# Residual tiles h + x formed by an accumulating DMA into an eight-slot ring, with the load, store and statistics semaphores rearranged

A Trainium2 kernel in raw Bass, reviewed for correctness before it was run.

## The reference

~~~python
import numpy as np
import jax
import jax.numpy as jnp
def _softmax(x, axis=-1):
    return jax.nn.softmax(x, axis=axis)
def _gelu(x):
    return jax.nn.gelu(x, approximate=True)
def _silu(x):
    return jax.nn.silu(x)
def _sigmoid(x):
    return jax.nn.sigmoid(x)
def _layernorm(x, axis=-1, eps=1e-05):
    m = jnp.mean(x, axis=axis, keepdims=True)
    v = jnp.var(x, axis=axis, keepdims=True)
    return (x - m) / jnp.sqrt(v + eps)
def _scatter_add(tgt, idx, src, axis=0):
    return tgt.at[idx].add(src)
def _segment_sum(src, seg, n):
    return jax.ops.segment_sum(src, seg, n)
kernel_name = 'mk_adaln_ffn_d1_seqx_r2_c5e9a0'
def setup_inputs(seed: int=0):
    np.random.seed(seed)
    _w = jnp.asarray
    def _rec_inputs():
        import jax
        import jax.numpy as jnp
        _rk = jax.random.key(seed)
        x = -0.000125 + 0.9999 * jax.random.normal(jax.random.fold_in(_rk, 1), (8, 512, 2048), jnp.float32)
        _lenS = 512 - jax.random.randint(jax.random.fold_in(_rk, 7), (8,), 0, max(1, 512 // 4) + 1, jnp.int32)
        _lenS2 = 512 - jax.random.randint(jax.random.fold_in(_rk, 8), (8,), 0, max(1, 512 // 4) + 1, jnp.int32)
        itok_B_6_15 = jax.random.randint(jax.random.fold_in(_rk, 11), (8,), 6, 16, jnp.int32)
        return (x, itok_B_6_15)
    x, itok_B_6_15 = _rec_inputs()
    def _L0_cond_setup():
        import jax, jax.numpy as jnp
        import numpy as np
        B, S, D_IN, D_OUT = (4, 1024, 2048, 2048)
        RANK, MAX_LORAS = (16, 32)
        key = jax.random.key(seed)
        ks = jax.random.split(key, 6)
        x = jax.random.normal(ks[0], (B, S, D_IN), dtype=jnp.float32)
        adapter_ids = jax.random.randint(ks[1], (B,), 0, MAX_LORAS)
        base_weight = jax.random.normal(ks[2], (D_OUT, D_IN), dtype=jnp.float32) * D_IN ** (-0.5)
        base_bias = jax.random.normal(ks[3], (D_OUT,), dtype=jnp.float32) * 0.01
        lora_A_w = jax.random.normal(ks[4], (MAX_LORAS, RANK, D_IN), dtype=jnp.float32) * D_IN ** (-0.5)
        lora_B_w = jax.random.normal(ks[5], (MAX_LORAS, D_OUT, RANK), dtype=jnp.float32) * RANK ** (-0.5)
        return {'x': x, 'adapter_ids': adapter_ids, 'base_weight': base_weight, 'base_bias': base_bias, 'lora_A_w': lora_A_w, 'lora_B_w': lora_B_w}
    _L0_cond_all = _L0_cond_setup()
    _L0_cond_in = {k: v for k, v in _L0_cond_all.items() if k in ('base_weight', 'base_bias', 'lora_A_w', 'lora_B_w')}
    del _L0_cond_all
    def _L0_ffn_setup():
        import jax, jax.numpy as jnp
        import numpy as np
        HID, BOT, RDIM, NSLOT, K, VB = (2048, 64, 48, 512, 8, 128)
        TAU_LOW, TAU_HIGH, EARLY_EXIT = (0.5, 2.0, 0.05)
        def _uncertainty(h, Wu1, bu1, Wu2, bu2):
            var = jnp.var(h, axis=-1)
            log_var = jnp.log1p(var)
            norm_var = log_var / (jnp.mean(log_var) + 1e-06)
            learned = (jax.nn.gelu(h @ Wu1.T + bu1) @ Wu2.T + bu2)[..., 0]
            return jnp.clip(norm_var * 0.5 + jax.nn.sigmoid(learned) * 2.5, 0.0, 5.0)
        key = jax.random.key(seed)
        ks = jax.random.split(key, 12)
        B, S = (2, 1024)
        return {'hidden_states': jax.random.normal(ks[0], (B, S, HID), dtype=jnp.float32), 'Wq': jax.random.normal(ks[1], (BOT, HID), dtype=jnp.float32) / np.sqrt(HID), 'Wr': jax.random.normal(ks[2], (RDIM, BOT), dtype=jnp.float32) / np.sqrt(BOT), 'aux_keys': jax.random.normal(ks[3], (NSLOT, BOT), dtype=jnp.float32) * 0.01, 'aux_values': jax.random.normal(ks[4], (NSLOT, HID), dtype=jnp.float32) * 0.02, 'Wvd': jax.random.normal(ks[5], (VB, HID), dtype=jnp.float32) * 0.1 / np.sqrt(HID), 'Wvu': jax.random.normal(ks[6], (HID, VB), dtype=jnp.float32) * 0.1 / np.sqrt(VB), 'Wu1': jax.random.normal(ks[7], (HID // 4, HID), dtype=jnp.float32) / np.sqrt(HID), 'bu1': jnp.zeros((HID // 4,), dtype=jnp.float32), 'Wu2': jax.random.normal(ks[8], (1, HID // 4), dtype=jnp.float32) * 0.01, 'bu2': jnp.zeros((1,), dtype=jnp.float32), 'gate_w1': jnp.float32(0.5), 'gate_bias': jnp.float32(-1.0), 'log_rel': jnp.zeros((NSLOT,), dtype=jnp.float32)}
    _L0_ffn_all = _L0_ffn_setup()
    _L0_ffn_in = {k: v for k, v in _L0_ffn_all.items() if k in ('Wq', 'Wr', 'aux_keys', 'aux_values', 'Wvd', 'Wvu', 'Wu1', 'bu1', 'Wu2', 'bu2', 'gate_w1', 'gate_bias', 'log_rel')}
    del _L0_ffn_all
    return {'x': x, 'itok_B_6_15': itok_B_6_15, 'L0_cond_base_weight': _L0_cond_in['base_weight'], 'L0_cond_base_bias': _L0_cond_in['base_bias'], 'L0_cond_lora_A_w': _L0_cond_in['lora_A_w'], 'L0_cond_lora_B_w': _L0_cond_in['lora_B_w'], 'L0_ffn_Wq': _L0_ffn_in['Wq'], 'L0_ffn_Wr': _L0_ffn_in['Wr'], 'L0_ffn_aux_keys': _L0_ffn_in['aux_keys'], 'L0_ffn_aux_values': _L0_ffn_in['aux_values'], 'L0_ffn_Wvd': _L0_ffn_in['Wvd'], 'L0_ffn_Wvu': _L0_ffn_in['Wvu'], 'L0_ffn_Wu1': _L0_ffn_in['Wu1'], 'L0_ffn_bu1': _L0_ffn_in['bu1'], 'L0_ffn_Wu2': _L0_ffn_in['Wu2'], 'L0_ffn_bu2': _L0_ffn_in['bu2'], 'L0_ffn_gate_w1': _L0_ffn_in['gate_w1'], 'L0_ffn_gate_bias': _L0_ffn_in['gate_bias'], 'L0_ffn_log_rel': _L0_ffn_in['log_rel']}
def reference(x, itok_B_6_15, L0_cond_base_weight, L0_cond_base_bias, L0_cond_lora_A_w, L0_cond_lora_B_w, L0_ffn_Wq, L0_ffn_Wr, L0_ffn_aux_keys, L0_ffn_aux_values, L0_ffn_Wvd, L0_ffn_Wvu, L0_ffn_Wu1, L0_ffn_bu1, L0_ffn_Wu2, L0_ffn_bu2, L0_ffn_gate_w1, L0_ffn_gate_bias, L0_ffn_log_rel):
    import jax
    import jax.numpy as jnp
    def _L0_cond_ref(x, adapter_ids, base_weight, base_bias, lora_A_w, lora_B_w):
        import jax, jax.numpy as jnp
        import numpy as np
        B, S, D_IN, D_OUT = (4, 1024, 2048, 2048)
        RANK, MAX_LORAS = (16, 32)
        result = jnp.einsum('bsd,od->bso', x, base_weight) + base_bias
        A = lora_A_w[adapter_ids]
        Bw = lora_B_w[adapter_ids]
        h = jnp.einsum('bsd,brd->bsr', x, A)
        lora_out = jnp.einsum('bsr,bor->bso', h, Bw)
        result = result + lora_out
        return result.astype(x.dtype)
    def _L0_ffn_ref(hidden_states, Wq, Wr, aux_keys, aux_values, Wvd, Wvu, Wu1, bu1, Wu2, bu2, gate_w1, gate_bias, log_rel):
        import jax, jax.numpy as jnp
        import numpy as np
        HID, BOT, RDIM, NSLOT, K, VB = (2048, 64, 48, 512, 8, 128)
        TAU_LOW, TAU_HIGH, EARLY_EXIT = (0.5, 2.0, 0.05)
        def _uncertainty(h, Wu1, bu1, Wu2, bu2):
            var = jnp.var(h, axis=-1)
            log_var = jnp.log1p(var)
            norm_var = log_var / (jnp.mean(log_var) + 1e-06)
            learned = (jax.nn.gelu(h @ Wu1.T + bu1) @ Wu2.T + bu2)[..., 0]
            return jnp.clip(norm_var * 0.5 + jax.nn.sigmoid(learned) * 2.5, 0.0, 5.0)
        query = hidden_states @ Wq.T
        rq = query @ Wr.T
        rk = aux_keys @ Wr.T
        router_scores = jnp.einsum('bsr,nr->bsn', rq, rk) / np.sqrt(RDIM) + log_rel
        top_scores, top_idx = jax.lax.top_k(router_scores, K)
        sel_keys = aux_keys[top_idx]
        attn = jnp.einsum('bsd,bskd->bsk', query, sel_keys) / np.sqrt(BOT) + log_rel[top_idx]
        w = jax.nn.softmax(attn, axis=-1)
        sel_vals = aux_values[top_idx]
        aux_out = jnp.einsum('bsk,bskh->bsh', w, sel_vals)
        aux_out = aux_out @ Wvd.T @ Wvu.T
        u = _uncertainty(hidden_states, Wu1, bu1, Wu2, bu2)
        u_norm = jnp.clip((u - TAU_LOW) / (TAU_HIGH - TAU_LOW), 0.0, 1.0)
        gate = jax.nn.sigmoid(gate_w1 * u_norm + gate_bias)
        gate = jnp.where(gate < EARLY_EXIT, 0.0, gate)
        return hidden_states + gate[..., None] * aux_out
    x = x + _L0_ffn_ref(_L0_cond_ref(x, itok_B_6_15, L0_cond_base_weight, L0_cond_base_bias, L0_cond_lora_A_w, L0_cond_lora_B_w), L0_ffn_Wq, L0_ffn_Wr, L0_ffn_aux_keys, L0_ffn_aux_values, L0_ffn_Wvd, L0_ffn_Wvu, L0_ffn_Wu1, L0_ffn_bu1, L0_ffn_Wu2, L0_ffn_bu2, L0_ffn_gate_w1, L0_ffn_gate_bias, L0_ffn_log_rel)
    return x
_drawn_inputs = setup_inputs
def setup_inputs(seed=0):
    import zlib
    import numpy as np
    out = dict(_drawn_inputs(seed))
    spreads = {'L0_ffn_bu1': (0.0, 2.0), 'L0_ffn_log_rel': (0.0, 2.0)}
    factors = {'L0_cond_base_bias': 8.0,
     'L0_ffn_Wq': 45.416,
     'L0_ffn_Wr': 50.331,
     'L0_ffn_aux_keys': 44.678,
     'L0_ffn_aux_values': 44.659,
     'L0_ffn_Wvd': 44.582,
     'L0_ffn_Wvu': 44.754,
     'L0_ffn_Wu1': 64.0,
     'L0_ffn_Wu2': 64.0}
    for name, (base, spread) in spreads.items():
        noise = np.random.default_rng([zlib.crc32(name.encode()), seed]).standard_normal(out[name].shape)
        drawn = base * np.exp(spread * noise) if base else spread * noise
        out[name] = jnp.asarray(drawn.astype(out[name].dtype))
    for name, factor in factors.items():
        out[name] = (out[name] * factor).astype(out[name].dtype)
    return out
~~~

## The kernel before

This version passed the check below.

Parts that the change does not touch are left out, as marked.

~~~python
import concourse.bass as bass
from concourse import mybir
from contextlib import ExitStack
P = 128
D = 2048
KT = D // P
NB = 8
S = 512
TT = S // P
RANK = 16
KL = 6 * RANK
BOT = 64
RDIM = 48
SLOTS = 512
VB = 128
FU = D // 4
FT = FU // P
NTOK = NB * S
HT = KT // 2
WT = HT * P
NPAIR = NB // 2
NPROD = 7
PAIR = NPROD * HT
TILES = NPAIR * PAIR
NX = 12
NXR = 8
NW = 3
NWR = 3
NST = 3
NBANK = 4
CHOSEN = 1.0e30
GROUP = 32
GROUPS = P // GROUP
M1, M2, M6, M7, M4, M5, M3 = range(NPROD)
H_PRODUCTS = (M2, M4, M5, M3)
# ... lines 36 to 55 left out
):
    f32 = mybir.dt.float32
    f32r = mybir.dt.float32r
    ALU = mybir.AluOpType
    ACT = mybir.ActivationFunctionType
    AX = mybir.AxisListType
    ADD, SUB, MULT = ALU.add, ALU.subtract, ALU.mult
    a7_dram = nc.dram_tensor("a7_dram", (TT, P, SLOTS), f32, kind="Internal").ap()
    r_dram = nc.dram_tensor("r_dram", (KT, P, 2, S), f32, kind="Internal").ap()
    h_dram = nc.dram_tensor("h_dram", (NB, KT, P, S), f32, kind="Internal").ap()
    s2_dram = nc.dram_tensor("s2_dram", (HT, P, S), f32, kind="Internal").ap()
    t_dram = nc.dram_tensor("t_dram", (3, HT, P, WT), f32, kind="Internal").ap()
    T1, T3, T4 = range(3)
    ctx = ExitStack()
    with ctx:
        def sem(name):
            return ctx.enter_context(nc.semaphore(name))
# ... lines 73 to 91 left out
        K = 1024
# ... lines 93 to 191 left out
        bank = [ctx.enter_context(nc.psum_tensor(f"bank{i}", [P, 512], f32)) for i in range(8)]
# ... lines 193 to 268 left out
        h_used = sem("h_used")
        u_done = sem("u_done")
        gelu_ready = sem("gelu_ready")
        acc_step = sem("acc_step")
        learned_done = sem("learned_done")
        tanh_ready = sem("tanh_ready")
        gate_step = sem("gate_step")
        mstep = sem("mstep")
        ln_ready = sem("ln_ready")
        mean_done = sem("mean_done")
        qb_ready = sem("qb_ready")
        qt_ready = sem("qt_ready")
        qf_ready = sem("qf_ready")
        qh_ready = sem("qh_ready")
        qab_ready = sem("qab_ready")
        sc_done = sem("sc_done")
        at_done = sem("at_done")
        sel_step = sem("sel_step")
        msk_step = sem("msk_step")
        exp_ready = sem("exp_ready")
        rsum_ready = sem("rsum_ready")
        wgt_ready = sem("wgt_ready")
        wt_done = sem("wt_done")
        wth_ready = sem("wth_ready")
        wtl_ready = sem("wtl_ready")
        z_done = sem("z_done")
        zh_ready = sem("zh_ready")
        zl_ready = sem("zl_ready")
        aux_done = sem("aux_done")
        r_ready = sem("r_ready")
        out_ready = sem("out_ready")
        step_out = [sem(f"step_out{i}") for i in range(4)]
        r67_in = [sem(f"r67_in{i}") for i in range(4)]
        ev_ready = sem("ev_ready")
        last6_ready = sem("last6_ready")
        pool6_ready = sem("pool6_ready")
        first_hi = sem("first_hi")
        first_lo = sem("first_lo")
        gated_act = sem("gated_act")
        last7_ready = sem("last7_ready")
        last_out = sem("last_out")
        SEL_STEPS = 2
        MSK_STEPS = 2
        GATE_STEPS = 8
        FOLD_STEPS = 2
        ACC_STEPS = FT + 2
# ... lines 315 to 326 left out
        PREP_AT = {1: (0,), 2: (1,), 3: (2,), 5: (3,), 7: (4, 5, 6, 7)}
# ... lines 328 to 341 left out
        W_PLACE = {(kind, g): n for n, (_, _, kind, g) in enumerate(entries)}
        def w_raw(kind, g):
            return wraw[:, W_PLACE[kind, g] % NWR, :]
        def wait_w(eng, kind, g):
            n = W_PLACE[kind, g]
            eng.wait_ge(w_in[n % NWR], 16 * (n // NWR + 1))
        MADE = {M7: ("t3", T3), M4: ("t4", T4)}
        def is_stored(n):
            kind, g = entries[n][2:4]
            return kind == "tile" and g < PAIR and tile_of(g)[1] in (M7, M4)
        def wait_stored(eng, kind, g):
            n = W_PLACE[kind, g]
            eng.wait_ge(t3_moved[n % NWR], 16 + 16 * sum(is_stored(i) for i in range(n % NWR, n + 1, NWR)))
        def wait_all_stored(eng):
            for place in range(NWR):
                eng.wait_ge(t3_moved[place], 16 + 16 * sum(is_stored(i) for i in range(place, len(entries), NWR)))
        def t_count(what, o):
            order = [(g, 0, "t1", i) for g, i in T1_AT.items()] + [(g, 1, "t2", i) for g, i in T2_AT.items()] \
# ... lines 360 to 363 left out
        FIRST_X = (("x12", 1), ("a21", 0), ("a21", 1), ("a21", 3), ("x12", 4), ("x12", 4), ("x12", 6), ("a21", 7))
# ... lines 365 to 376 left out
        X_PLACE = {e: n for n, e in enumerate(x_entries)}
        OPERAND = {"x11": M1, "x12": M2, "x22s": M6, "x22": M4, "x22b": M5, "x12s": M3}
        SOURCE = {M1: "x11", M2: "x12", M6: "x22s", M4: "x22", M5: "x22b", M3: "x12s"}
        def x_raw(name, p, k):
            return xraw[:, X_PLACE[name, p, k] % NXR, :]
        def wait_x(eng, name, p, k):
            n = X_PLACE[name, p, k]
            eng.wait_ge(xr_in[n % NXR], 16 * (n // NXR + 1))
        def wait_x_used(eng, i):
            n, k = i // HT, i % HT
            if k == HT - 1:
                eng.wait_ge(main_done, (n + 1) * HT)
            else:
                eng.wait_ge(x_used, n * (HT - 1) + k + 1)
        def prepared(p, q):
            return (p, q + 1) if q < M3 else (p + 1, M1)
        B_SPLIT = {(M1, 5): 0, (M2, 2): 1, (M7, 6): 2, (M4, 2): 3, (M4, 6): 4, (M5, 2): 5, (M5, 6): 6, (M3, 2): 7}
# ... lines 394 to 396 left out
        def b_chunk(p, q, o):
            return 8 * p + 2 * H_PRODUCTS.index(q) + o // 4
        def stored(eng, done):
            for i in range(NST):
                eng.wait_ge(h_out[i], 16 * ((done - i + NST - 1) // NST))
        STATS_AT = {(M1, 3): -2, (M1, 5): -1}
        def segment(p, q):
# ... lines 404 to 413 left out
        LAST = (NPAIR - 1) * PAIR
        VALUES_AT = {LAST + M7 * HT + i: i for i in range(KT)}
        def values_count(i):
            return i + 1 + 1 + (i >= 4)
        STEPS = NB * KT
        SCORE_AT = {2: 0, 5: 1, 8: 2, 11: 3}
        MASK_AT = {3: 0, 6: 1, 9: 2, 12: 3}
        NORM_AT = {4: 0, 7: 1, 10: 2, 13: 3}
        TURN_AT = {5: 0, 8: 1, 11: 2, 14: 3}
        Z_AT = {9: 0, 15: 1}
        NPRE = 2 * KT
        NAUX = STEPS - NPRE
        def aux_of(step):
            return step - NPRE if step >= NPRE else None
        EARLY = NB - 1
        SEQ = []
        for b in range(NB - 1):
            SEQ += [(b, t) for t in range(TT)] + ([(EARLY, b)] if b < TT else [])
        POS = {bt: n for n, bt in enumerate(SEQ)}
        QSEQ = [0, EARLY] + list(range(1, NB - 1))
        QPOS = {b: n for n, b in enumerate(QSEQ)}
# ... lines 435 to 443 left out
        BY_DVE = 9
# ... lines 445 to 450 left out
            if b < NB - 2:
                return aux_bank
            if b == NB - 2 and o in (6, 7):
                return u_ps[o - 6]
            if b == NB - 2:
                return (q_ps, aux_bank)[o % 2] if o < BY_DVE else (u_ps[2], u_ps[3])[(o - BY_DVE) % 2]
            return (s_ps, wz_ps, aux_bank, u_ps[3], u_ps[0], u_ps[1], u_ps[2], q_ps)[o % 8]
        def evacuated(j):
            return r_x[:, j, :] if j < 4 else r_h[:, j - 4, :]
        block = ctx.enter_context(nc.Block())
        @block.sync
        def _(sp):
            def adapter(b):
                return sp.value_load(ids_sb[0:1, bass.ds(b, 1)], min_val=0, max_val=lora_a.shape[0] - 1)
            def load_w(n):
                when, _, kind, g = entries[n]
                if n >= NWR:
                    _, _, old, og = entries[n - NWR]
                    if old == "tile":
# ... lines 470 to 549 left out
            def load_h(m):
                c, k = m // KT, m % KT
                if m == 0:
                    sp.wait_ge(v_ready, HT * NPAIR)
                    sp.wait_ge(h_ready, h_index(NPAIR - 1, M5, HT - 1) + 1)
                wait(sp, hl_ready, m - 3)
                if k == 0 and c % 2 == 0:
                    stored(sp, 4 * HT * (c // 2 + 1))
                sp.dma_start(hraw[:, m % 4, :], h_dram[c, k]).then_inc(hr_in[m % 4], 16)
            def load_r(n):
                if n < NPRE:
                    b, o = NB - 1 - n // KT, n % KT
                else:
                    b, o = (n - NPRE) // KT, n % KT
                if n == 0:
                    sp.wait_ge(main_done, TILES - 1)
                    stored(sp, h_index(NPAIR - 1, M5, HT - 1) + 1)
                if n == KT:
                    stored(sp, 4 * HT * NPAIR)
                wait(sp, r_ready, n - 3)
                sp.dma_start(r_x[:, n % 4, :], x[b, o]).then_inc(rxh_in[n % 4], 16)
                if 4 <= n < NPRE + 4:
                    sp.wait_ge(step_out[n % 4], 16 * (n // 4))
                elif n >= NPRE + 4:
                    sp.wait_ge(out_ready, n - 4 - NPRE + 1)
                sp.dma_start(r_h[:, n % 4, :], h_dram[b, o]).then_inc(rxh_in[n % 4], 16)
            def load_last(k):
                if k < KT - 1:
                    sp.wait_ge(h_used, (NB - 1) * KT + k + 1)
                else:
                    sp.wait_ge(u_done, NB * FT)
                if k == 0:
                    for i in range(4):
                        sp.wait_ge(step_out[i], 16 * NPRE // 4)
                sp.dma_start(r67[k][:], r_dram[k]).then_inc(r67_in[k // 4], 16)
            sp.dma_start(ids_sb[:], ids).then_inc(ids_in, 16)
            load_first(0)
# ... lines 587 to 658 left out
                    sp.dma_start(fac[96:97, :], log_rel).then_inc(keys_in, 16)
            while nw < len(entries):
                load_w(nw)
                nw += 1
            def load_a7(t):
                sp.wait_ge(wt_done, (NB - 2) * TT + t + 1)
                if t == 0:
                    sp.wait_ge(a7_out, 16 * TT)
                sp.dma_start(att[:, t, :], a7_dram[t]).then_inc(a7_in, 16)
            load_r(0)
            load_r(1)
            for step in range(STEPS):
                if step + 4 < STEPS:
                    load_h(step + 4)
                if step + 2 < STEPS:
                    load_r(step + 2)
                if step >= (NB - 1) * KT + 3:
                    load_last(step - (NB - 1) * KT - 3)
                if step - (NB - 1) * KT in (7, 10, 13):
                    load_a7((step - (NB - 1) * KT - 7) // 3)
            load_a7(TT - 1)
            for k in range(KT - 3, KT):
                load_last(k)
            def store6(o):
                if o < BY_DVE:
# ... lines 684 to 694 left out
            for i in range(4):
                sp.wait_ge(step_out[i], 16 * STEPS // 4)
            sp.wait_ge(last_out, 16 * 2 * KT)
        @block.gpsimd
        def _(pool):
# ... lines 700 to 717 left out
            def make_s2(p, k):
                wait_x(pool, "x22s", p, k)
                pool.wait_ge(s3_ready, HT * p + k + 1)
                tile = x_raw("x22s", p, k)
                pool.tensor_tensor(tile, tile, v_t[:, k, :], ADD).then_inc(s2_ready, 1)
            def make_s1(p, k):
                wait_x(pool, "b21", p, k)
                wait_x(pool, "x22b", p, k)
                tile = x_raw("x22b", p, k)
                pool.tensor_tensor(tile, tile, x_raw("b21", p, k), ADD).then_inc(s1_ready, 1)
            def make_s4(p, k):
                wait_x(pool, "x12s", p, k)
# ... lines 730 to 747 left out
                    pool.memset(g_b[BOT:P, :].bitcast(f32), 0.0).then_inc(consts, 1)
                    pool.wait_ge(consts, 5)
                    pool.memset(k_b[BOT:P, :].bitcast(f32), 0.0).then_inc(consts, 1)
                    pool.wait_ge(consts, 6)
            wait_x_used(pool, x_index(NPAIR - 1, M3, HT - 1))
            pool.wait_ge(s4_ready, HT * NPAIR)
            pool.memset(qb[BOT:P, :].bitcast(f32), 1.0).then_inc(qb_ready, 1)
            pool.wait_ge(qb_ready, 1)
            for n in range(STEPS):
                pool.wait_ge(rxh_in[n % 4], 32 * (n // 4 + 1))
                if n < KT:
                    pool.wait_ge(h7l_ready, n + 1)
                pool.tensor_tensor(r_h[:, n % 4, :], r_h[:, n % 4, :], r_x[:, n % 4, :], ADD).then_inc(r_ready, 1)
                if n == KT + 2:
                    pool.wait_ge(h7_used, KT)
                    pool.wait_ge(r_ready, n + 1)
                    pool.memset(qb7[BOT:P, :].bitcast(f32), 1.0).then_inc(qb_ready, 1)
                    pool.wait_ge(qb_ready, 2)
            pool.wait_ge(r_ready, STEPS)
            pool.wait_ge(wgt_ready, len(SEQ) + TT // 2)
            for j in range(KT - BY_DVE):
                o = BY_DVE + j
                pool.wait_ge(r67_in[o // 4], 4 * 16)
                pool.wait_ge(ev_ready, j + 1)
                pool.tensor_tensor(r67[o][:, 0, :], evacuated(j), r67[o][:, 0, :], ADD).then_inc(pool6_ready, 1)
        @block.scalar
        def _(act):
            def to_hi(dst, src):
                return act.activation(dst, src, ACT.Copy)
            def keep_m1(g):
# ... lines 778 to 782 left out
            def split_w_hi(g):
# ... lines 784 to 791 left out
                else:
# ... lines 793 to 795 left out
                    src = w_raw("tile", g)
                to_hi(wsp[:, g % NW, 0, :], src).then_inc(wh_ready, 1)
                if p == 0 and q in MADE:
                    act.dma_start(t_dram[MADE[q][1], o], src).then_inc(t3_moved[W_PLACE["tile", g] % NWR], 16)
# ... lines 800 to 802 left out
            def split_a_hi(p):
# ... lines 804 to 806 left out
                to_hi(a_sp[:, 0:HT, 1, 0:RANK], a_raw[:, 1, 0:HT, :])
                to_hi(a_sp[:, :, 3, 0:RANK], a_raw[:, 1, :, :]).then_inc(ah_ready, 1)
            def split_b_hi(p, j):
                act.wait_ge(b_in, 6 * 16 * (8 * p + j + 1))
                wait(act, lb_done, (8 * p + j - 1) * 4)
                to_hi(b_sp[:, j % 2, :], b_raw[:]).then_inc(bh_ready, 1)
            def split_x_hi(p, q, k):
                i = x_index(p, q, k)
# ... lines 815 to 822 left out
                else:
# ... lines 824 to 830 left out
                    src = x_raw(SOURCE[q], p, k)
                to_hi(x_hi(i), src).then_inc(xh_ready, 1)
                if q == M6:
                    if p > 0:
# ... lines 835 to 845 left out
            def square_and_store(g):
# ... lines 847 to 849 left out
                act.wait_ge(h_ready, n + 1)
                act.dma_start(h_dram[b, of], stage[:, n % NST, 0, :]).then_inc(h_out[n % NST], 16)
                act.activation(stage[:, n % NST, 1, :], stage[:, n % NST, 0, :], ACT.Square).then_inc(sq_ready, 1)
            def copy_stats(seg):
                act.wait_ge(stats_done, seg + 1)
                for i in range(GROUPS):
                    rows = slice(i * GROUP, (i + 1) * GROUP)
# ... lines 857 to 859 left out
            def wvd_split_hi(j):
                act.wait_ge(wvd_in, 16)
                kk = slice(j * HT, (j + 1) * HT)
                to_hi(wvd_hi[:, kk, :], wvd_sb[:, kk, :]).then_inc(vh_ready, 1)
            def values_split_hi(i):
                act.wait_ge(values_ready[i % 2], 16 * (i // 2 + 1))
# ... lines 866 to 916 left out
            def split_wq_hi():
                wait_w(act, "wq", 0)
                act.wait_ge(lora2_done, NPAIR)
                to_hi(wq_sp[:, :, 0:BOT], w_raw("wq", 0).rearrange("p (k f) -> p k f", k=KT)).then_inc(wqh_ready, 1)
            def split_wvu_hi(j):
                wait_w(act, "wvu", j)
                act.wait_ge(h_ready, 4 * HT * NPAIR)
                to_hi(wvu_sp[:, 0, j * WT:(j + 1) * WT], w_raw("wvu", j)).then_inc(vuh_ready, 1)
            def h_hi(m):
                act.wait_ge(hr_in[m % 4], 16 * (m // 4 + 1))
# ... lines 927 to 929 left out
                if m == 2:
                    act.wait_ge(lb_done, 4 * HT * NPAIR)
                to_hi(h_sp[m % 4][:, 0, :], hraw[:, m % 4, :]).then_inc(hh_ready, 1)
            def first_w_hi(j):
                f = slice(j * WT // 4, (j + 1) * WT // 4)
                if j < 3:
                    act.wait_ge(t3_moved[j], 16)
                    to_hi(wsp[:, 0, 0, f], t_res[:, 0, f]).then_inc(first_hi, 1)
                else:
                    act.wait_ge(t_moved[0], 16)
                    to_hi(wsp[:, 0, 0, f], t_res[:, 0, f]).then_inc(wh_ready, 1)
            act.wait_ge(consts, 1)
            act.activation(nmax[:, 0:1], ones[:, 0:1], ACT.Copy)
# ... lines 943 to 1009 left out
                act.wait_ge(u_done, FT * c + m + 1)
                if m == 0:
                    wait(act, acc_step, ACC_STEPS * c)
                if c == 0 and m == 0:
                    act.wait_ge(fold_step, FOLD_STEPS * NB)
                    stored(act, 4 * HT * NPAIR)
                act.activation(gact[:, m, :], u_ps[m][:], ACT.Gelu_apprx_tanh, bias=bu1_sb[:, m:m + 1])\
                    .then_inc(gelu_ready, 1)
            def h7_hi(n):
                act.wait_ge(rxh_in[n % 4], 32 * (n // 4 + 1))
                wait(act, h7_used, n - 1)
                to_hi(h7_sp[n % 2][:, 0, :], r_h[:, n % 4, :]).then_inc(h7h_ready, 1)
            def query_copy(b):
                if b == EARLY:
                    act.wait_ge(h7_used, KT)
                    ps = aux_bank
                else:
                    act.wait_ge(h_used, (b + 1) * KT)
                    ps = q_ps
                wait(act, qf_ready, QPOS[b])
                if b == 0:
# ... lines 1031 to 1071 left out
            def wt_hi(i):
                b, t = i // TT, i % TT
                act.wait_ge(wt_done, i + 1)
                if t % 2 == 0 and i < NB * TT - 2:
                    wait(act, z_done, b * (TT // 2) + t // 2)
                to_hi(wt_place(b, t // 2)[:, 0, :, t % 2, :], turn_bank(i)[:].rearrange("p (s t) -> p s t", s=TT)).then_inc(wth_ready, 1)
            def z_hi(b, half):
                act.wait_ge(z_done, b * (TT // 2) + half + 1)
                wait(act, aux_done, (b - 1) * KT)
                to_hi(z_sp[:, b % 2, 0, half * 2 * P:(half + 1) * 2 * P], z_bank(b, half)[:, 0:2 * P])\
                    .then_inc(zh_ready, 1)
            def store_pre(n):
                act.wait_ge(r_ready, n + 1)
                act.dma_start(r_dram[n % KT, :, 1 - n // KT, :], r_h[:, n % 4, :]).then_inc(step_out[n % 4], 16)
            def store_out(a):
                act.wait_ge(out_ready, a + 1)
                act.dma_start(out[a // KT, a % KT], o_st[:, a % 4, :]).then_inc(step_out[a % 4], 16)
            def store_step(step):
                if step < NPRE:
                    store_pre(step)
                else:
                    store_out(step - NPRE)
            def evacuate(j):
                a = NAUX + BY_DVE + j
                act.wait_ge(aux_done, aux_count(a))
                if j == 0:
                    act.wait_ge(r_ready, STEPS)
                    act.wait_ge(out_ready, NAUX)
                act.activation(evacuated(j), aux_place(a)[:], ACT.Copy).then_inc(ev_ready, 1)
            for step in range(STEPS):
                c, k = step // KT, step % KT
                b = c - 1
                if step + 2 < STEPS:
                    h_hi(step + 2)
                if c == 0:
                    h7_hi(k)
# ... lines 1108 to 1130 left out
                        sigmoid_gate(b)
                    if k in TURN_AT:
                        wt_hi(b * TT + TURN_AT[k])
                    if k in Z_AT:
                        z_hi(b, Z_AT[k])
                    if k == 4 and c == 1:
                        query_copy(EARLY)
                    if k == 6 and c == 1:
                        query_hi(EARLY)
                if step > 0:
                    store_step(step - 1)
            b, i = NB - 1, (NB - 1) * TT
            for m in range(FT):
                gelu(b, m)
            evacuate(0)
            evacuate(1)
            store_step(STEPS - 1)
            sigmoid_learned(b)
            sigmoid_gate(b)
            evacuate(2)
            gated_by_act(1)
            gated_by_act(3)
            wt_hi(i)
            wt_hi(i + 1)
            evacuate(3)
            wt_hi(i + 2)
# ... lines 1157 to 1163 left out
        def _(dve):
            def lo(dst, src, hi):
                return dve.tensor_tensor(dst, src, hi.bitcast(f32), SUB)
            def split_w_lo(g):
                p, q, o = tile_of(g)
                dve.wait_ge(wh_ready, g + 1)
                src = t_res[:, o, :] if q == M6 or (p == 0 and q == M1) else w_raw("tile", g)
                lo(wsp[:, g % NW, 1, :], src, wsp[:, g % NW, 0, :]).then_inc(wl_ready, 1)
            def make_t1(o):
                wait_w(dve, "t1", o)
# ... lines 1174 to 1184 left out
            def split_a_lo(p):
                dve.wait_ge(ah_ready, p + 1)
                lo(a_sp[:, :, 0, RANK:], a_raw[:, 0, :, :], a_sp[:, :, 0, 0:RANK])
                lo(a_sp[:, 0:HT, 1, RANK:], a_raw[:, 1, 0:HT, :], a_sp[:, 0:HT, 1, 0:RANK])
                lo(a_sp[:, :, 3, RANK:], a_raw[:, 1, :, :], a_sp[:, :, 3, 0:RANK]).then_inc(al_ready, 1)
            def split_b_lo(p, j):
                dve.wait_ge(bh_ready, 8 * p + j + 1)
                lo(b_sp[64:KL, j % 2, :], b_raw[64:KL, :], b_sp[64:KL, j % 2, :]).then_inc(bl_ready, 1)
            def split_x_lo(p, q, k):
                i = x_index(p, q, k)
                dve.wait_ge(xh_ready, i + 1)
                src = v_t[:, k, :] if q == M7 or (p == 0 and q == M1) else x_raw(SOURCE[q], p, k)
                lo(x_lo(i), src, x_hi(i)).then_inc(xl_ready, 1)
            def ax1_lo(p):
                dve.wait_ge(ax1h_ready, p + 1)
                lo(ax1[32:64, :], lora_ps[0:32, :], ax1[0:32, :]).then_inc(ax1_ready, 1)
            def ax2_lo(p):
                dve.wait_ge(ax2h_ready, p + 1)
                lo(ax2[0:32, :], lora_ps[32:64, :], ax2[32:64, :]).then_inc(ax2_ready, 1)
            def combine(g):
                p, q, o = tile_of(g)
                ps = main_ps[g % NBANK][:]
                if q == M6:
                    dve.wait_ge(main_done, g + 1)
                    dve.wait_ge(h_ready, h_index(p, M2, o) + 1)
                    dve.tensor_tensor(u_t[:, o, :], ps, u_t[:, o, :], ADD).then_inc(u_ready, 1)
                if q == M7:
                    dve.wait_ge(main_done, g + 1)
                    dve.wait_ge(u_ready, HT * p + o + 1)
                    dve.wait_ge(xl_ready, x_index(p, M7, o) + 1)
                    dve.wait_ge(s2_ready, HT * p + o + 1)
                    dve.tensor_tensor(v_t[:, o, :], ps, u_t[:, o, :], ADD).then_inc(v_ready, 1)
                if q == M5:
                    dve.wait_ge(main_done, g + 1)
                    dve.wait_ge(u_ready, HT * p + o + 1)
                    dve.tensor_tensor(u_t[:, o, :], ps, u_t[:, o, :], ADD).then_inc(u4_ready, 1)
            def finish(g):
                p, q, o = tile_of(g)
# ... lines 1223 to 1240 left out
                dve.scalar_tensor_tensor(stage[:, n % NST, 0, :], main_ps[g % NBANK][:], bias_sb[:, of:of + 1], rest,
                                         ADD, ADD).then_inc(h_ready, 1)
            def add_sums(g):
                p, q, o = tile_of(g)
# ... lines 1245 to 1287 left out
            def split_wu_lo(j):
                raw = w_raw("wu", j).rearrange("p (k f) -> p k f", k=2)
                for i in range(2):
                    k = 2 * j + i
                    dve.wait_ge(wuh_ready, k + 1)
                    lo(wu[k][:, 1, :], raw[:, i, :], wu[k][:, 0, :]).then_inc(wul_ready, 1)
            def split_wq_lo():
                dve.wait_ge(wqh_ready, 1)
                lo(wq_sp[:, :, BOT:], w_raw("wq", 0).rearrange("p (k f) -> p k f", k=KT), wq_sp[:, :, 0:BOT])\
                    .then_inc(wql_ready, 1)
            def split_wvu_lo(j):
                dve.wait_ge(vuh_ready, j + 1)
                f = slice(j * WT, (j + 1) * WT)
                lo(wvu_sp[:, 1, f], w_raw("wvu", j), wvu_sp[:, 0, f]).then_inc(vul_ready, 1)
            def h_lo(m):
                dve.wait_ge(hh_ready, m + 1)
                lo(h_sp[m % 4][:, 1, :], hraw[:, m % 4, :], h_sp[m % 4][:, 0, :]).then_inc(hl_ready, 1)
            def first_w_lo(j):
                f = slice(j * WT // 4, (j + 1) * WT // 4)
                if j < 3:
                    dve.wait_ge(first_hi, j + 1)
                    lo(wsp[:, 0, 1, f], t_res[:, 0, f], wsp[:, 0, 0, f]).then_inc(first_lo, 1)
                else:
                    dve.wait_ge(wh_ready, 1)
                    lo(wsp[:, 0, 1, f], t_res[:, 0, f], wsp[:, 0, 0, f]).then_inc(wl_ready, 1)
            split_x_lo(0, M1, 0)
            first_w_lo(0)
# ... lines 1315 to 1379 left out
                    finish(g - 1)
            finish(TILES - 1)
            add_sums(TILES - 2)
            split_wu_lo(7)
            add_sums(TILES - 1)
            def carry():
                dve.memset(carrier[:], 0.0)
            def h7_lo(n):
                dve.wait_ge(h7h_ready, n + 1)
                lo(h7_sp[n % 2][:, 1, :], r_h[:, n % 4, :], h7_sp[n % 2][:, 0, :]).then_inc(h7l_ready, 1)
            def query_sum(b):
                ps = aux_bank if b == EARLY else q_ps
                dve.wait_ge(qt_ready, QPOS[b] + 1)
                wait(dve, qab_ready, QPOS[b])
                wait(dve, qh_ready, 2 * QPOS[b])
                dve.tensor_tensor(q_sum[:], ps[0:BOT, :], q_top[:], ADD).then_inc(qf_ready, 1)
            def query_lo(b):
                a_q = qa7 if b == EARLY else qa
                dve.wait_ge(qh_ready, 2 * QPOS[b] + 1)
                dve.wait_ge(qf_ready, QPOS[b] + 1)
                if 1 <= b < EARLY:
                    dve.wait_ge(at_done, POS[b - 1, TT - 1] + 1)
                lo(a_q[BOT:P, :], q_sum[:], a_q[0:BOT, :]).then_inc(qab_ready, 1)
            def selected(n):
                b, t = SEQ[n]
# ... lines 1405 to 1413 left out
            def masked(n):
# ... lines 1415 to 1420 left out
                elif b > 0:
                    dve.wait_ge(wt_done, (b - 1) * TT + t + 1)
                dve.scalar_tensor_tensor(tile, rep[:, n % 2, :], CHOSEN, s_ps[:], SUB, ADD).then_inc(msk_step, 1)
                dve.wait_ge(msk_step, MSK_STEPS * n + 1)
                wait(dve, exp_ready, n - 3)
                dve.tensor_reduce(nmax[:, col:col + 1], tile, AX.X, ALU.max, negate=True).then_inc(msk_step, 1)
            def normalise(n):
                b, t = SEQ[n]
# ... lines 1429 to 1449 left out
            def z_lo(b, half):
                f = slice(half * 2 * P, (half + 1) * 2 * P)
                dve.wait_ge(zh_ready, b * (TT // 2) + half + 1)
                lo(z_sp[:, b % 2, 1, f], z_bank(b, half)[:, 0:2 * P], z_sp[:, b % 2, 0, f]).then_inc(zl_ready, 1)
            def variances():
                dve.wait_ge(stats_ready, NB)
                dve.tensor_scalar(mean_t[:], stats[:, :, 0, :], 1.0 / D, None, MULT).then_inc(mstep, 1)
                dve.wait_ge(mstep, 1)
                dve.tensor_tensor(mean_t[:], mean_t[:], mean_t[:], MULT).then_inc(mstep, 1)
                dve.wait_ge(mstep, 2)
                dve.scalar_tensor_tensor(var_t[:], stats[:, :, 1, :], 1.0 / D, mean_t[:], MULT, SUB).then_inc(mstep, 1)
                dve.wait_ge(mstep, 3)
                dve.tensor_scalar(var_t[:], var_t[:], 0.0, None, ALU.max).then_inc(mstep, 1)
            def sum_of_logs():
                dve.wait_ge(ln_ready, 1)
                dve.tensor_reduce(rowsum[:], norm_t[:].rearrange("p b t -> p (b t)"), AX.X, ADD).then_inc(mstep, 1)
            def mean_of_logs():
                dve.wait_ge(mean_done, 1)
                dve.tensor_scalar(inv_t[:], mean_ps, 1.0 / NTOK, 1e-6, MULT, ADD).then_inc(mstep, 1)
                dve.wait_ge(mstep, 6)
                dve.reciprocal(inv_t[:], inv_t[:]).then_inc(mstep, 1)
                dve.wait_ge(mstep, 7)
                dve.tensor_scalar(norm_t[:], norm_t[:], inv_t[:], 0.5, MULT, MULT).then_inc(mstep, 1)
            def gelu_sum(c, m):
                step = ACC_STEPS * c
                if m == 0:
                    wait(dve, acc_step, step)
# ... lines 1477 to 1483 left out
            def fold_acc(c):
# ... lines 1485 to 1488 left out
                if c == 0:
                    dve.wait_ge(stats_done, NB)
                wait(dve, learned_done, c)
                dve.tensor_reduce(part[:, 0:TT * GROUPS], blocks(gact[:, 0, :], TT * GROUPS), AX.X, ADD)\
                    .then_inc(acc_step, 1)
            def clipped(c):
                step = GATE_STEPS * c
                dve.wait_ge(tanh_ready, 2 * c + 1)
                dve.tensor_scalar(un[:], sg[:], 1.25, 1.25, MULT, ADD).then_inc(gate_step, 1)
                dve.wait_ge(gate_step, step + 1)
                dve.wait_ge(mstep, 8)
                dve.tensor_tensor(un[:], un[:], norm_t[:, c, :], ADD).then_inc(gate_step, 1)
                dve.wait_ge(gate_step, step + 2)
                dve.tensor_scalar(un[:], un[:], 0.0, 5.0, ALU.max, ALU.min).then_inc(gate_step, 1)
# ... lines 1503 to 1506 left out
            def gate(c):
                step = GATE_STEPS * c
                g = gt[:, c % 2, :]
                dve.wait_ge(tanh_ready, 2 * c + 2)
                dve.tensor_scalar(g, g, 0.5, 0.5, MULT, ADD).then_inc(gate_step, 1)
                dve.wait_ge(gate_step, step + 6)
                dve.tensor_scalar(keep[:], g, 0.05, None, ALU.is_ge).then_inc(gate_step, 1)
                dve.wait_ge(gate_step, step + 7)
                dve.tensor_tensor(g, g, keep[:], MULT).then_inc(gate_step, 1)
            def add_out(a):
                dve.wait_ge(aux_done, a + 1)
                dve.wait_ge(r_ready, NPRE + a + 1)
                dve.wait_ge(step_out[a % 4], 16 * ((NPRE + a) // 4))
                dve.tensor_tensor(o_st[:, a % 4, :], aux_bank[:], r_h[:, a % 4, :], ADD).then_inc(out_ready, 1)
            def add_last6(o):
                a = NAUX + o
                dve.wait_ge(aux_done, aux_count(a))
                dve.wait_ge(r67_in[o // 4], 4 * 16)
                dve.tensor_tensor(r67[o][:, 0, :], aux_place(a)[:], r67[o][:, 0, :], ADD).then_inc(last6_ready, 1)
            def add_last7(o):
                a = NAUX + KT + o
                dve.wait_ge(aux_done, aux_count(a))
                dve.wait_ge(r67_in[o // 4], 4 * 16)
                dve.tensor_tensor(r67[o][:, 1, :], aux_place(a)[:], r67[o][:, 1, :], ADD).then_inc(last7_ready, 1)
            for step in range(STEPS):
                c, k = step // KT, step % KT
# ... lines 1533 to 1605 left out
        def _(pe):
            def lora_b(g):
# ... lines 1608 to 1618 left out
                pe.matmul(main_ps[g % NBANK][:], b_sp[:, chunk % 2, (o % 4) * P:(o % 4 + 1) * P], ax[:],
                          start=False, stop=True, skip_group_check=True).then_inc(lb_done, 1)
            def lora_a_step(p, q, k):
                i = x_index(p, q, k)
# ... lines 1623 to 1755 left out
            def score_pass(n):
# ... lines 1757 to 1763 left out
                pe.matmul(s_ps[:], a_q[:, tok], g_a[:], start=True, stop=False)
                pe.matmul(s_ps[:], b_q[:, tok], g_b[:], start=False, stop=True).then_inc(sc_done, 1)
            def attention_pass(n):
                b, t = SEQ[n]
# ... lines 1768 to 1770 left out
                pe.matmul(s_ps[:], a_q[:, tok], k_a[:], start=True, stop=False)
                pe.matmul(s_ps[:], b_q[:, tok], k_b[:], start=False, stop=True).then_inc(at_done, 1)
            def turn_pass(i):
                b, t = i // TT, i % TT
# ... lines 1775 to 1799 left out
            def aux_pass(a):
# ... lines 1801 to 1806 left out
                elif a < NAUX:
                    pe.wait_ge(out_ready, a)
                elif a == NAUX:
                    pe.wait_ge(qf_ready, NB)
                elif a == NAUX + 1:
                    pe.wait_ge(out_ready, NAUX)
                elif b == NB - 2 and o in (6, 7):
                    pe.wait_ge(wtl_ready, (NB - 1) * TT + o - 3)
# ... lines 1815 to 1831 left out
                pe.matmul(ps, wvu_sp[:, 0, f], z_sp[:, b % 2, 1, :], start=False, stop=False)
                pe.matmul(ps, wvu_sp[:, 1, f], z_sp[:, b % 2, 0, :], start=False, stop=True).then_inc(aux_done, 1)
            for step in range(STEPS):
                c, k = step // KT, step % KT
# ... lines 1836 to 1844 left out
                        score_pass(POS[b, SCORE_AT[k]])
                    if k == KT - 2 and early_tile(c) is not None:
                        score_pass(POS[EARLY, early_tile(c)])
                elif k == 4:
                    stats_pass(NB - 2)
                elif k == 6:
                    stats_pass(NB - 1)
                elif k == 13:
                    pe.wait_ge(mstep, 5)
                    pe.matmul(mean_ps, ones[:], rowsum[:], start=True, stop=True).then_inc(mean_done, 1)
                if 0 <= step - Q7_LAG < KT:
                    query7_pass(step - Q7_LAG)
                u_pass(step)
                if k == 1 and c < EARLY:
                    query_pass(step - 1)
                if k > 0 and c < EARLY:
                    query_pass(step)
                if c >= 1 and k in SCORE_AT:
                    attention_pass(POS[b, SCORE_AT[k]])
# ... lines 1864 to 1884 left out
def kernel(**inputs):
# ... lines 1886 to 1921 left out
    for name, a in given.items():
        a = np.ascontiguousarray(a)
        arrays[f"in_{name}"] = a
        args.append(nc.dram_tensor(f"in_{name}", a.shape, mybir.dt.from_np(a.dtype), kind="ExternalInput").ap())
    out_t = nc.dram_tensor("out_0", (NB, KT, P, S), mybir.dt.float32, kind="ExternalOutput").ap()
# ... lines 1927 to 1931 left out
~~~

## The change

The residual sum h + x moves off the GpSimd ALU. SP loads h into a ring of eight tiles made of `r_x` and `r_h`, and GpSimd adds x on top with `dma_start(..., accum_op=ADD)`, so x needs no staging tile and loads run four steps ahead instead of two. Two `r_in` semaphores replace `r_ready`. The mean matmul now reports on `stats_done`, which frees `mean_done` and keeps the semaphore total unchanged.

~~~diff
--- before.py
+++ after.py
@@ -274,9 +274,8 @@
         tanh_ready = sem("tanh_ready")
         gate_step = sem("gate_step")
         mstep = sem("mstep")
         ln_ready = sem("ln_ready")
-        mean_done = sem("mean_done")
         qb_ready = sem("qb_ready")
         qt_ready = sem("qt_ready")
         qf_ready = sem("qf_ready")
         qh_ready = sem("qh_ready")
@@ -294,9 +293,9 @@
         z_done = sem("z_done")
         zh_ready = sem("zh_ready")
         zl_ready = sem("zl_ready")
         aux_done = sem("aux_done")
-        r_ready = sem("r_ready")
+        r_in = [sem(f"r_in{i}") for i in range(2)]
         out_ready = sem("out_ready")
         step_out = [sem(f"step_out{i}") for i in range(4)]
         r67_in = [sem(f"r67_in{i}") for i in range(4)]
         ev_ready = sem("ev_ready")
@@ -456,8 +455,14 @@
                 return (q_ps, aux_bank)[o % 2] if o < BY_DVE else (u_ps[2], u_ps[3])[(o - BY_DVE) % 2]
             return (s_ps, wz_ps, aux_bank, u_ps[3], u_ps[0], u_ps[1], u_ps[2], q_ps)[o % 8]
         def evacuated(j):
             return r_x[:, j, :] if j < 4 else r_h[:, j - 4, :]
+        def r_t(n):
+            return (r_x if n % 8 < 4 else r_h)[:, n % 4, :]
+        def r_source(n):
+            return (NB - 1 - n // KT, n % KT) if n < NPRE else ((n - NPRE) // KT, n % KT)
+        def wait_r(eng, n):
+            eng.wait_ge(r_in[n % 2], 16 * (n // 2 + 1))
         block = ctx.enter_context(nc.Block())
         @block.sync
         def _(sp):
             def adapter(b):
@@ -556,24 +561,20 @@
                 if k == 0 and c % 2 == 0:
                     stored(sp, 4 * HT * (c // 2 + 1))
                 sp.dma_start(hraw[:, m % 4, :], h_dram[c, k]).then_inc(hr_in[m % 4], 16)
             def load_r(n):
-                if n < NPRE:
-                    b, o = NB - 1 - n // KT, n % KT
-                else:
-                    b, o = (n - NPRE) // KT, n % KT
+                b, o = r_source(n)
                 if n == 0:
                     sp.wait_ge(main_done, TILES - 1)
                     stored(sp, h_index(NPAIR - 1, M5, HT - 1) + 1)
                 if n == KT:
                     stored(sp, 4 * HT * NPAIR)
-                wait(sp, r_ready, n - 3)
-                sp.dma_start(r_x[:, n % 4, :], x[b, o]).then_inc(rxh_in[n % 4], 16)
-                if 4 <= n < NPRE + 4:
-                    sp.wait_ge(step_out[n % 4], 16 * (n // 4))
-                elif n >= NPRE + 4:
-                    sp.wait_ge(out_ready, n - 4 - NPRE + 1)
-                sp.dma_start(r_h[:, n % 4, :], h_dram[b, o]).then_inc(rxh_in[n % 4], 16)
+                wait(sp, rxh_in[n % 4], 16 * (n // 4))
+                if n >= 8 and n - 8 < NPRE:
+                    sp.wait_ge(step_out[n % 4], 16 * ((n - 8) // 4 + 1))
+                elif n >= 8:
+                    sp.wait_ge(out_ready, n - 8 - NPRE + 1)
+                sp.dma_start(r_t(n), h_dram[b, o]).then_inc(rxh_in[n % 4], 16)
             def load_last(k):
                 if k < KT - 1:
                     sp.wait_ge(h_used, (NB - 1) * KT + k + 1)
                 else:
@@ -664,15 +665,15 @@
                 sp.wait_ge(wt_done, (NB - 2) * TT + t + 1)
                 if t == 0:
                     sp.wait_ge(a7_out, 16 * TT)
                 sp.dma_start(att[:, t, :], a7_dram[t]).then_inc(a7_in, 16)
-            load_r(0)
-            load_r(1)
+            for n in range(4):
+                load_r(n)
             for step in range(STEPS):
                 if step + 4 < STEPS:
                     load_h(step + 4)
-                if step + 2 < STEPS:
-                    load_r(step + 2)
+                if step + 4 < STEPS:
+                    load_r(step + 4)
                 if step >= (NB - 1) * KT + 3:
                     load_last(step - (NB - 1) * KT - 3)
                 if step - (NB - 1) * KT in (7, 10, 13):
                     load_a7((step - (NB - 1) * KT - 7) // 3)
@@ -753,18 +754,21 @@
             pool.wait_ge(s4_ready, HT * NPAIR)
             pool.memset(qb[BOT:P, :].bitcast(f32), 1.0).then_inc(qb_ready, 1)
             pool.wait_ge(qb_ready, 1)
             for n in range(STEPS):
-                pool.wait_ge(rxh_in[n % 4], 32 * (n // 4 + 1))
+                b, o = r_source(n)
+                pool.wait_ge(rxh_in[n % 4], 16 * (n // 4 + 1))
                 if n < KT:
                     pool.wait_ge(h7l_ready, n + 1)
-                pool.tensor_tensor(r_h[:, n % 4, :], r_h[:, n % 4, :], r_x[:, n % 4, :], ADD).then_inc(r_ready, 1)
+                if n >= 2:
+                    wait_r(pool, n - 2)
+                pool.dma_start(r_t(n), x[b, o], accum_op=ADD).then_inc(r_in[n % 2], 16)
                 if n == KT + 2:
                     pool.wait_ge(h7_used, KT)
-                    pool.wait_ge(r_ready, n + 1)
                     pool.memset(qb7[BOT:P, :].bitcast(f32), 1.0).then_inc(qb_ready, 1)
                     pool.wait_ge(qb_ready, 2)
-            pool.wait_ge(r_ready, STEPS)
+            wait_r(pool, STEPS - 2)
+            wait_r(pool, STEPS - 1)
             pool.wait_ge(wgt_ready, len(SEQ) + TT // 2)
             for j in range(KT - BY_DVE):
                 o = BY_DVE + j
                 pool.wait_ge(r67_in[o // 4], 4 * 16)
@@ -1015,11 +1019,11 @@
                     stored(act, 4 * HT * NPAIR)
                 act.activation(gact[:, m, :], u_ps[m][:], ACT.Gelu_apprx_tanh, bias=bu1_sb[:, m:m + 1])\
                     .then_inc(gelu_ready, 1)
             def h7_hi(n):
-                act.wait_ge(rxh_in[n % 4], 32 * (n // 4 + 1))
+                act.wait_ge(rxh_in[n % 4], 16 * (n // 4 + 1))
                 wait(act, h7_used, n - 1)
-                to_hi(h7_sp[n % 2][:, 0, :], r_h[:, n % 4, :]).then_inc(h7h_ready, 1)
+                to_hi(h7_sp[n % 2][:, 0, :], r_t(n)).then_inc(h7h_ready, 1)
             def query_copy(b):
                 if b == EARLY:
                     act.wait_ge(h7_used, KT)
                     ps = aux_bank
@@ -1080,23 +1084,19 @@
                 wait(act, aux_done, (b - 1) * KT)
                 to_hi(z_sp[:, b % 2, 0, half * 2 * P:(half + 1) * 2 * P], z_bank(b, half)[:, 0:2 * P])\
                     .then_inc(zh_ready, 1)
             def store_pre(n):
-                act.wait_ge(r_ready, n + 1)
-                act.dma_start(r_dram[n % KT, :, 1 - n // KT, :], r_h[:, n % 4, :]).then_inc(step_out[n % 4], 16)
+                wait_r(act, n)
+                act.dma_start(r_dram[n % KT, :, 1 - n // KT, :], r_t(n)).then_inc(step_out[n % 4], 16)
             def store_out(a):
                 act.wait_ge(out_ready, a + 1)
                 act.dma_start(out[a // KT, a % KT], o_st[:, a % 4, :]).then_inc(step_out[a % 4], 16)
-            def store_step(step):
-                if step < NPRE:
-                    store_pre(step)
-                else:
-                    store_out(step - NPRE)
             def evacuate(j):
                 a = NAUX + BY_DVE + j
                 act.wait_ge(aux_done, aux_count(a))
                 if j == 0:
-                    act.wait_ge(r_ready, STEPS)
+                    wait_r(act, STEPS - 2)
+                    wait_r(act, STEPS - 1)
                     act.wait_ge(out_ready, NAUX)
                 act.activation(evacuated(j), aux_place(a)[:], ACT.Copy).then_inc(ev_ready, 1)
             for step in range(STEPS):
                 c, k = step // KT, step % KT
@@ -1136,16 +1136,18 @@
                     if k == 4 and c == 1:
                         query_copy(EARLY)
                     if k == 6 and c == 1:
                         query_hi(EARLY)
-                if step > 0:
-                    store_step(step - 1)
+                if 0 <= step - 2 < NPRE:
+                    store_pre(step - 2)
+                if step > NPRE:
+                    store_out(step - 1 - NPRE)
             b, i = NB - 1, (NB - 1) * TT
             for m in range(FT):
                 gelu(b, m)
             evacuate(0)
             evacuate(1)
-            store_step(STEPS - 1)
+            store_out(NAUX - 1)
             sigmoid_learned(b)
             sigmoid_gate(b)
             evacuate(2)
             gated_by_act(1)
@@ -1385,9 +1387,9 @@
             def carry():
                 dve.memset(carrier[:], 0.0)
             def h7_lo(n):
                 dve.wait_ge(h7h_ready, n + 1)
-                lo(h7_sp[n % 2][:, 1, :], r_h[:, n % 4, :], h7_sp[n % 2][:, 0, :]).then_inc(h7l_ready, 1)
+                lo(h7_sp[n % 2][:, 1, :], r_t(n), h7_sp[n % 2][:, 0, :]).then_inc(h7l_ready, 1)
             def query_sum(b):
                 ps = aux_bank if b == EARLY else q_ps
                 dve.wait_ge(qt_ready, QPOS[b] + 1)
                 wait(dve, qab_ready, QPOS[b])
@@ -1463,9 +1465,9 @@
             def sum_of_logs():
                 dve.wait_ge(ln_ready, 1)
                 dve.tensor_reduce(rowsum[:], norm_t[:].rearrange("p b t -> p (b t)"), AX.X, ADD).then_inc(mstep, 1)
             def mean_of_logs():
-                dve.wait_ge(mean_done, 1)
+                dve.wait_ge(stats_done, NB + 1)
                 dve.tensor_scalar(inv_t[:], mean_ps, 1.0 / NTOK, 1e-6, MULT, ADD).then_inc(mstep, 1)
                 dve.wait_ge(mstep, 6)
                 dve.reciprocal(inv_t[:], inv_t[:]).then_inc(mstep, 1)
                 dve.wait_ge(mstep, 7)
@@ -1514,11 +1516,11 @@
                 dve.wait_ge(gate_step, step + 7)
                 dve.tensor_tensor(g, g, keep[:], MULT).then_inc(gate_step, 1)
             def add_out(a):
                 dve.wait_ge(aux_done, a + 1)
-                dve.wait_ge(r_ready, NPRE + a + 1)
+                wait_r(dve, NPRE + a)
                 dve.wait_ge(step_out[a % 4], 16 * ((NPRE + a) // 4))
-                dve.tensor_tensor(o_st[:, a % 4, :], aux_bank[:], r_h[:, a % 4, :], ADD).then_inc(out_ready, 1)
+                dve.tensor_tensor(o_st[:, a % 4, :], aux_bank[:], r_t(NPRE + a), ADD).then_inc(out_ready, 1)
             def add_last6(o):
                 a = NAUX + o
                 dve.wait_ge(aux_done, aux_count(a))
                 dve.wait_ge(r67_in[o // 4], 4 * 16)
@@ -1850,9 +1852,9 @@
                 elif k == 6:
                     stats_pass(NB - 1)
                 elif k == 13:
                     pe.wait_ge(mstep, 5)
-                    pe.matmul(mean_ps, ones[:], rowsum[:], start=True, stop=True).then_inc(mean_done, 1)
+                    pe.matmul(mean_ps, ones[:], rowsum[:], start=True, stop=True).then_inc(stats_done, 1)
                 if 0 <= step - Q7_LAG < KT:
                     query7_pass(step - Q7_LAG)
                 u_pass(step)
                 if k == 1 and c < EARLY:
~~~

## The check

The check is the build for the chip, then a run in the instruction-level simulator with its race detector on. The run must end, and the outputs must be finite and agree with the reference within bounds. The ways it can end:

A. it passes
B. a data race: two accesses to the same memory (SBUF, PSUM or DRAM) that nothing orders, a PSUM bank conflict among them
C. a semaphore race: a wait that different increments can meet, or an increment or clear that is not ordered with a wait and can change what the wait sees
D. deadlock or hang: instructions wait on each other for ever, whether the build finds the cycle, the simulator stops, or the run times out
E. NaN or inf turns up in an output or on the way
F. wrong values: finite, but they differ from the reference by more than the check allows
G. a read of memory that was never written or still holds another tile's data, or an access out of bounds
H. the build refuses the kernel: no space, an operand or instruction that the hardware rules do not allow, or a check of the builder such as low-precision accumulation
I. the chip stops the program with an error

## The review, before the run

**Tile lifetime.** `load_r(n)` writes `r_t(n)`. For n < 16, `h7_hi` and `h7_lo` read it, and the accumulate waits for `h7l_ready, n + 1`. The accumulate also waits for `rxh_in[n % 4]` at `16 * (n // 4 + 1)`. `store_pre` and `add_out` wait for `r_in`. Slot n is refilled by load n+8, after the store (n < 32) or after `out_ready` (n >= 32). The intended order is right.

**`rxh_in`.** SP waits for `16 * (n // 4)` before issuing load n, so load n-4 has landed and one load per semaphore is in flight. Safe.

**`r_in`.** `wait_r(pool, n - 2)` precedes accumulate n, so each of the two semaphores has one DMA in flight. Final counts are 64 × 16 each, matching `wait_r` for 126 and 127. Safe.

**`step_out`, the doubtful place.** Stores n-8 and n-4 both increment `step_out[n % 4]`. In the old code `load_r(n)` waited for store n-4 before tile n existed, so store n could not start until store n-4 had landed. The ring is now eight deep but there are still four semaphores.

Take n = 8. `load_r(8)` waits `step_out[0] >= 16`, meant for store 0. Store 4 uses the same semaphore, and the question is whether it can be issued before store 0 lands.
- ACT issues store 4 at step 6, after `h_hi(8)`, `h7_hi(6)` and `wait_r(act, 4)`.
- `wait_r(act, 4)` needs load 4, which has no `step_out` wait because n < 8.
- `h7_hi(6)` needs load 6, which likewise has none.
- `h_hi(8)` needs `load_h(8)`. SP issues that at its step 4, just before `load_r(8)`. The newest residual load it implies is `load_r(7)`, which has no store wait either.

Nothing therefore makes store 0 land before store 4 starts.

In general, store n at ACT step n+2 implies only that SP passed `load_r(n + 3)`, which covers store n-5. Store n-4 is covered by `load_r(n + 4)`, which follows `load_h(n + 4)` in SP's order. The chain is one short.

The DMA engines page of the Trainium skill says one DMA raises its semaphore in parts from up to 16 engines, and that completion is not FIFO per issuing engine. Parts of store 4 can therefore complete the 16 while store 0 is still reading `r_x[:, 0, :]`. `load_r(8)` then overwrites that slot. The same holds for loads 8 to 35.

Elsewhere the kernel avoids this: `r67_in` is waited only at its group total, and `rxh_in` and `r_in` got explicit waits. The likely report is a semaphore race on `step_out`; the overwrite of the slot is its data-race face.

**End of the prefix.** For n = 36..39 the wait is 128, the sum of all eight prefix stores on that semaphore. `store_out(0..3)` follow `add_out`, which waits for the same 128. Safe.

**`stats_done`.** `copy_stats(seg)` waits for `seg + 1` and `fold_acc` for NB, so PE makes eight increments. The mean matmul at k == 13 makes the ninth, and `mean_of_logs` waits for NB + 1. One in-order producer; safe.

**Deadlock.** Load n waits for store n-8, issued at ACT step n-6 while SP is at step n-4. No cycle. GpSimd stalls at n = 18 for `h7_used`, and ACT first needs accumulate 19 at step 21, one step later than before.

**Evacuation.** `evacuated(j)` reuses ring slots after both `r_in` totals and `out_ready, NAUX`. Safe.

**Build.** The skill's DMA page puts accumulate on GpSimd's queue, which is used here, and no cast is involved. The semaphore count is unchanged: two out, two in. Residual risk is a use of a removed name in lines not shown.

**Numerics.** fp32 h + x as before, and the h7 split reads the tile before x is added.

Least trust: `sp.wait_ge(step_out[n % 4], 16 * ((n - 8) // 4 + 1))`.

A 20%, B 9%, C 61%, D 2%, E 1%, F 2%, G 1%, H 3%, I 1%.

Forecast: C.

## The result

The version failed with a semaphore race.

~~~text
SemaphoreRace: Activation (I-6268) increments semaphore 240:step_out0 from 16 to 32 and is not ordered after SP (I-2328)'s wait for it >= 16, which can be met by Activation (I-6225) (incremented it to 16) and also by this update: on hardware the wait may pass after either.
~~~

## The repair

A later version passed the same check. Against the failing version:

~~~diff
--- before.py
+++ after.py
@@ -1080,18 +1080,19 @@
                     wait(act, z_done, b * (TT // 2) + t // 2)
                 to_hi(wt_place(b, t // 2)[:, 0, :, t % 2, :], turn_bank(i)[:].rearrange("p (s t) -> p s t", s=TT)).then_inc(wth_ready, 1)
             def z_hi(b, half):
                 act.wait_ge(z_done, b * (TT // 2) + half + 1)
                 wait(act, aux_done, (b - 1) * KT)
                 to_hi(z_sp[:, b % 2, 0, half * 2 * P:(half + 1) * 2 * P], z_bank(b, half)[:, 0:2 * P])\
                     .then_inc(zh_ready, 1)
             def store_pre(n):
                 wait_r(act, n)
+                wait(act, step_out[n % 4], 16 * (n // 4))
                 act.dma_start(r_dram[n % KT, :, 1 - n // KT, :], r_t(n)).then_inc(step_out[n % 4], 16)
             def store_out(a):
                 act.wait_ge(out_ready, a + 1)
                 act.dma_start(out[a // KT, a % KT], o_st[:, a % 4, :]).then_inc(step_out[a % 4], 16)
             def evacuate(j):
                 a = NAUX + BY_DVE + j
                 act.wait_ge(aux_done, aux_count(a))
                 if j == 0:
                     wait_r(act, STEPS - 2)
~~~

## Why

The ring grew to eight tiles while the store semaphores stayed at four. `r_t(n)` reuses a slot after eight loads, but `store_pre(n)` still ends in `.then_inc(step_out[n % 4], 16)`. Stores n-8 and n-4 therefore share the semaphore on which `load_r(n)` waits for store n-8.

**Reading the message.** `step_out0` is incremented only by stores whose number is a multiple of four. Its first increment, to 16, is `store_pre(0)`, so I-6225 is that store. Its second, from 16 to 32, is `store_pre(4)`, so I-6268 is that one. SP's only printed wait for 16 on this semaphore is in `load_r(8)`, where `16 * ((n - 8) // 4 + 1)` is 16. That is I-2328. The wait is meant for store 0, and the checker says that store 4 can also meet it.

**Why nothing orders store 4.** ACT calls `store_pre(step - 2)`, so store 4 belongs to its step 6. Before it, ACT has done `h_hi(8)`, which needs `load_h(8)`. SP issues `load_h(8)` in its step 4, and `load_r(8)` comes after it in the same step. ACT can therefore reach store 4 while SP has not yet passed the wait in `load_r(8)`.

`wait_r(act, 4)` does not help: it needs load 4, and loads 0 to 7 have no wait on `step_out` at all. In general store n at ACT step n+2 implies that SP has passed `load_r(n + 3)`, which covers store n-5. Store n-4, the one that shares the semaphore, is covered by `load_r(n + 4)`, one call too late.

**Why the old version passed.** Its `load_r(n)` waited `sp.wait_ge(step_out[n % 4], 16 * (n // 4))` before loading the h tile. Tile n could not exist before store n-4 had landed, and store n needed tile n. With a reuse distance of four and four semaphores, each semaphore had one store in flight. The change moved the distance to eight and with it lost that side effect.

**The repair.** It is one line, before the store's `dma_start`: `wait(act, step_out[n % 4], 16 * (n // 4))`. Store 4 is now issued only once `step_out0` has reached 16, and only store 0 can bring it there. The wait in `load_r(8)` can then be met by store 0 alone. The same holds for every later prefix store.

This is a cure and not a silencing: no count of a later store can reach the semaphore while the earlier store is in flight. It does not order store 4 after SP's wait. It makes that wait already satisfied by the right store, and the check accepted it. For n < 4 the count is 0; the body of the helper `wait` is not printed, but it is called with counts of zero and below elsewhere. No cycle arises, since ACT issued store n-4 four of its steps earlier. The diff holds nothing else.

**Not settled.** The run reports one pair only. Whether the checker would also have named the pairs for loads 9 to 35 is not shown, and parts of ACT's step are left out. Eight store semaphores indexed by `n % 8` would also keep stores n-8 and n-4 apart, but only if four more semaphores are left for the kernel, which is not shown, and with a recount of every wait on `step_out` (not run).

## On a chip

It could do harm: the Trainium skill's DMA page says that a DMA raises its semaphore in parts, one per SDMA engine, and that with two DMAs in flight on one semaphore the later one's early parts can fill the earlier one's count. `load_r(8)` could then overwrite `r_x` slot 0 while store 0 is still reading it, and `r_dram` would receive raw h of a later tile in some partitions. This rests on that page and the code; no chip run is shown, nor how often the timing would allow it.

## The review in hindsight

The forecast was right in letter and in place: it named `step_out`, stores 0 and 4, and the wait in `load_r(8)`, the three parties that the counts in the tool's message point to.

The deciding step was to compare the new ring depth with the unchanged number of semaphores, and then to count the chain: store n "implies only that SP passed `load_r(n + 3)`, which covers store n-5". It also took SP's order within a step, `load_h` before `load_r`, into account, and that order is what leaves the chain one short.

One link was left open. "`h7_hi(6)` needs load 6, which likewise has none" passes over that function's other wait, `wait(act, h7_used, n - 1)`, which goes through PE, and the accumulate's wait on `h7l_ready`. Either could have led back to a later SP load. For h tiles the path closes: at step 6 ACT has made tiles up to `h_hi(8)`, and PE can have used no later one, so no `load_h` behind `load_r(8)` is implied.

"The same holds for loads 8 to 35" is the same arithmetic, but the run confirms only load 8.

## What to carry to other kernels

When a ring of buffers is made deeper, recount every semaphore that is indexed by slot. If it keeps the old modulus, two DMAs may be in flight on it, and a wait for the older one's count can be met by the newer. Look also at what the removed waits ordered by the way: here a load's wait had kept the stores on each semaphore one at a time. Give each slot in flight its own semaphore, or wait only at the total, as for `r67_in`, or see that the issuer is ordered after the earlier count before it issues the next DMA, for example by a wait of its own, as the repair that passed does; then check again whether two DMAs can still be in flight on one semaphore under a wait for the older one's count.
